# A change to a kernel

A Trainium2 kernel in raw Bass. Each change is traced through the code before it is run; then its result is given, and at the end why.

## The inputs

From the reference program:

~~~python
kernel_name = 'mk_gnn_preln_d2_gnn_r32_a3cde5'
~~~

The reference program's inputs, by name, type and shape:

~~~text
x: float32 [3125, 128]
src: int32 [100000]
dst: int32 [100000]
edge_weight: float32 [100000]
L0_gnn_ln1_g: float32 [128]
L0_gnn_ln1_b: float32 [128]
L0_gnn_W_head: float32 [128, 128]
L0_gnn_W_tail: float32 [128, 128]
L0_gnn_W_ent: float32 [128, 128]
L0_gnn_attn: float32 [1, 8, 16]
L0_gnn_ln2_g: float32 [128]
L0_gnn_ln2_b: float32 [128]
L0_gnn_W_ff1: float32 [512, 128]
L0_gnn_b_ff1: float32 [512]
L0_gnn_W_ff2: float32 [128, 512]
L0_gnn_b_ff2: float32 [128]
L1_gnn_W0: float32 [128, 128]
L1_gnn_b0: float32 [128]
L1_gnn_W1: float32 [128, 128]
L1_gnn_b1: float32 [128]
L1_gnn_W2: float32 [128, 128]
L1_gnn_b2: float32 [128]
~~~

## The kernel

This version passes the check below. Parts that the changes do not touch are left out, as marked.

~~~python
from contextlib import ExitStack
import concourse.bass as bass
from concourse import mybir
F32 = mybir.dt.float32
BF16 = mybir.dt.bfloat16
I32 = mybir.dt.int32
ALU = mybir.AluOpType
ACT = mybir.ActivationFunctionType
AX = mybir.AxisListType
P = 128
N_NODES = 3125
N_EDGES = 100000
F = 128
BN = 125
NB = N_NODES // BN
HEADS, HD = 8, 16
D_FF = 4 * F
FFC = D_FF // P
HOPS, ALPHA, SLOPE, EPS = 5, 0.15, 0.2, 1e-5
LAYERS = 3
TILES = -(-N_EDGES // P)
CHUNKS = 16
ITEM_COUNT = N_EDGES // P + NB
G = 4
SLOTS = 4
PER_ITER = G * SLOTS
ITEMS = -(-ITEM_COUNT // PER_ITER) * PER_ITER
ITERS = ITEMS // PER_ITER
GROUPS = ITERS * SLOTS
CI = ITEMS // CHUNKS
L = CI * P
GB = -(-GROUPS // P)
KB = -(-ITEMS // P)
BANK = 512
BPB = BANK // F
BANKS = -(-NB // BPB)
BIG = 1e30
EVEN = BN // 16 * 16
EVEN_TILES = TILES // 16 * 16
PAD_ITEMS = ITEMS - ITEM_COUNT
FULL_ITERS = ITERS - PAD_ITEMS
assert PAD_ITEMS < CI and CI == ITERS
AHEAD = SLOTS - 1
TABLES = HOPS - 1
WN = 5
WINDOWS = N_NODES // WN
WPB = BN // WN
WIN_ITEM_COUNT = N_EDGES // P + WINDOWS
BG = 4
BSLOTS = SLOTS // 2
BUILD_HOPS = HOPS - 1
KW = -(-WIN_ITEM_COUNT // P)
WIN_ITEMS = KW * P
BUILD_ITERS = WIN_ITEMS // (BUILD_HOPS * BSLOTS * BG)
CELL = NB * WN
assert CELL == BN
ROW = P
WIN_SPARE = BSLOTS * BG
RING = 5
assert 1 < FULL_ITERS < BUILD_ITERS < ITERS and SLOTS == 2 * BSLOTS and BG * NB * WN <= BANK
assert WINDOWS * WN == N_NODES and WPB * WN == BN and BUILD_ITERS * BUILD_HOPS * BSLOTS * BG == WIN_ITEMS
NEXT_BANK = (5, 6, 5, 6, 7)
assert NB % RING == 0 and len(NEXT_BANK) == RING
KEY = 32
assert KEY > NB
ROUND = 1.5 * 2.0 ** 23
PROJ = [(q // 2 * BANKS + q % 2 * BPB, min(NB, q // 2 * BANKS + (BPB if q % 2 == 0 else BANKS))) for q in range(7)]
assert PROJ[0][0] == 0 and PROJ[-1][1] == NB and all(p[1] == q[0] for p, q in zip(PROJ, PROJ[1:])) and 2 * BPB - 1 == BANKS
SCANS = 4
EXP_PARTS = 3
RADIX_BITS = 6
RADIX = 1 << RADIX_BITS
SORT_PASSES = 2
assert N_NODES + BN < RADIX ** SORT_PASSES
W_SUMS = (NB + 1) * F
MASKS = 10
ON_PE = 2
PE_CHUNK = CHUNKS - ON_PE
SPLIT = 3
KEY_BASE = 0x3000
REP = 4
assert PER_ITER == CHUNKS and ITEMS % CHUNKS == 0 and CHUNKS * HEADS == P and NB * BN == N_NODES
assert W_SUMS + NB + 1 <= BANKS * BANK and BANKS < 8
def bank_buckets(k):
    return k * BPB, min(NB, (k + 1) * BPB)
PARTS = ((0, (BANKS + 1) // 2), ((BANKS + 1) // 2, BANKS))
def part_buckets(part):
    return part[0] * BPB, min(NB, part[1] * BPB)
def gnn_stack(nc, a, out):
    ctx = ExitStack()
    with ctx:
        def sb(name, shape, dt=F32):
            return ctx.enter_context(nc.sbuf_tensor(name, shape, dt))
        def sem(name):
            return ctx.enter_context(nc.semaphore(name))
        def dram(name, shape, dt=F32):
            return nc.dram_tensor(name, shape, dt, kind="Internal").ap()
        tab_he = dram("tab_he", (P * NB, 2 * F))
        edge_fe = dram("edge_fe", (P, ITEMS, F))
        tab_f = dram("tab_f", (P * NB, F))
        FIELDS = ("src", "dst", "edge_weight")
# ... lines 102 to 112 left out
        ps = ctx.enter_context(nc.psum_tensor("ps", [P, 8 * BANK], F32))
        def bank(k, n=BANK):
            return ps[:, k * BANK:k * BANK + n]
# ... lines 116 to 127 left out
        iota_bn = iota_p[:, 0:BN]
# ... lines 129 to 166 left out
        picks = sb("picks", [P, ON_PE, NB, P], BF16)
        src_row = sb("src_row", [P, ON_PE, P], BF16)
        node_key = sb("node_key", [P, NB, REP], BF16)
# ... lines 170 to 172 left out
        U = sb("U", [P, 3 * L])
# ... lines 174 to 176 left out
        KEY_MAIN = L - P
# ... lines 178 to 180 left out
        def part(n):
            at[0] += n
            assert at[0] <= 3 * L
            return U[:, at[0] - n:at[0]]
# ... lines 185 to 198 left out
        hot = hot_flat.rearrange("p (s g f) -> p s g f", s=SLOTS, g=G)
# ... lines 200 to 214 left out
        def sort_part(*shape):
            n = shape[0] if len(shape) == 1 else shape[0] * shape[1]
            sort_at[0] += n
            assert sort_at[0] <= 2 * NB * F
            v = U[:, sort_at[0] - n:sort_at[0]]
            return v if len(shape) == 1 else v.rearrange("p (t c) -> p t c", c=shape[1])
# ... lines 221 to 246 left out
        def gap_part(s_, j, n):
            gap_at[0] += s_ * j * n
            return gap_f[:, gap_at[0] - s_ * j * n:gap_at[0]].rearrange("p (s j n) -> p s j n", s=s_, j=j)
# ... lines 250 to 258 left out
        def cells_of(u):
            return ring[u][0:BN].rearrange("p (w n) -> p w n", n=ROW)[:, :, 0:CELL].rearrange(
                "p w (b d) -> p w b d", b=NB)
        turned_q = hot_flat[:, 0:RING * BN].rearrange("p (u n) -> p u n", n=BN)
        def split_of(b0, b1):
            return split_low[:, b0:b1] if b1 <= 16 else split_high[:, b0 - 16:b1 - 16]
        def rest_of(k):
            b0, b1 = bank_buckets(k)
            return rest[0:BN, k % SLOTS, 0:(b1 - b0) * F].rearrange("p (b f) -> p b f", f=F)
        src_keys = sem("src_keys")
        srcs_out = sem("srcs_out")
        src_row_in = [sem(f"src_row_in{t}") for t in range(ON_PE)]
        picks_made = [sem(f"picks_made{t}") for t in range(ON_PE)]
        picks_out = [sem(f"picks_out{t}") for t in range(ON_PE)]
# ... lines 273 to 279 left out
        gaps_ready = sem("gaps_ready")
        spots_ready = sem("spots_ready")
# ... lines 282 to 356 left out
        got = [sem(f"got{k}") for k in range(SLOTS)]
        got_first = [sem(f"got_first{k}") for k in range(SLOTS)]
        got_second = [sem(f"got_second{k}") for k in range(SLOTS)]
# ... lines 360 to 365 left out
        gcn_done = sem("gcn_done")
        msgs_ready = sem("msgs_ready")
        groups_done = sem("groups_done")
        step_link = sem("step_link")
# ... lines 370 to 393 left out
        ff1_out = sem("ff1_out")
        ff2_done = sem("ff2_done")
        ff2_out = sem("ff2_out")
        x_again = sem("x_again")
        x_used = sem("x_used")
        y_out = sem("y_out")
        def staged_before(s):
            return GROUPS + AHEAD + (s - 1) * GROUPS
        def got_at(s, r, k, r0):
            each = G if s == 0 else G - 2
            before = 0 if s == 0 else G * ITERS + (G - 2) * ITERS * (s - 1)
            if k < SLOTS - 1:
                return r * (16 * each) + 16 * (before + each)
            assert s == 0
            if r0 < FULL_ITERS:
                return r * (16 * each) + 16 * each
            return r * (16 * (each - 1)) + 16 * (FULL_ITERS + each - 1)
        def led_at(s, r):
            return r * 16 + 16 * (ITERS * (s - 1) + 1)
        def picked_before(s):
            return (s - 1) * ITERS
        def cut(*at):
            return list(zip(at[:-1], at[1:]))
        def msgs_before(s):
            return GROUPS + 1 + (GROUPS + s * GROUPS if s else 0)
        def msgs_of(s):
            return 1 if s else 2
        def item_of(r, k, ahead=0):
            return r * PER_ITER + (k + ahead) * G
        def win_item(s, r, u, j=0):
            return r * (BSLOTS * BG) + ((s - 1) * BUILD_ITERS * BSLOTS * BG + u * BG + j)
        def steps_before(s):
            return (s - 1) * BUILD_ITERS * BSLOTS
        WIN_COUNT_AT, WIN_GATHER_AT, WIN_ROWS_AT, WIN_TURN_AT, WIN_OUT_AT = 8, 14, 22, 26, 31
        KEY_LOAD_AT, KEY_AT, KEY_AT2 = 33, 38, 40
        KEY_PER_ITER = CHUNKS // 4
        WHY_BOUNDED = "a count of the NB bounds at or below the item"
        WHY_WINDOWS = "a window or a spare row after them"
        def buckets_of(pe, i):
            _, b = nc.values_load_multi_w_load_instructions(bucket_row[0:1, bass.ds(i, G)], engines=(pe.engine,),
                                                            min_val=0, max_val=NB,
                                                            skip_runtime_bounds_check_because=WHY_BOUNDED)
            return b
        def proj_view(q, col):
            k, n = q % 2 * BPB, PROJ[q][1] - PROJ[q][0]
            return ps[0:BN, k * BANK:(k + n) * BANK].rearrange("p (k n) -> p k n", n=BANK)[:, :, col * F:(col + 1) * F]
        def turned_rows(v):
            return ps[:, (4, 6, 0)[v] * BANK:(4, 6, 0)[v] * BANK + KB * P]
        def nodes_of(table):
            return table.rearrange("(b p) f -> p b f", p=BN)
        def rows_of(table):
            return table.rearrange("(p b) f -> p b f", p=P)
        LOADS = 3 + 3 + LAYERS + 6 + LAYERS
        block = ctx.enter_context(nc.Block())
        @block.sync
        def _(sp):
# ... lines 450 to 490 left out
            for t in range(ON_PE):
                sp.sem_inc(picks_out[t], 16)
            sp.wait_ge(table_ready, 1)
            sp.dma_start(rows_of(tab_he[:, 0:F]), na).then_inc(table_out, 16)
            sp.dma_start(rows_of(tab_he[:, F:2 * F]), x_sb).then_inc(table_out, 16)
            def load_src_row(r, t):
                sp.dma_start(src_row[:, t, :], item_src_d[bass.ds(r, 1), t, :].rearrange(
                    "o e -> (o e)").partition_broadcast(P)).then_inc(src_row_in[t], 16)
            sp.wait_ge(srcs_out, 16 * steps)
            for t in range(ON_PE):
                load_src_row(0, t)
            for r0, r1 in cut(0, WIN_OUT_AT, FULL_ITERS, ITERS):
                if r0 == WIN_OUT_AT:
                    sp.wait_ge(win_known, 1)
                    sp.dma_start(win_d.rearrange("(k p) -> p k", p=P), win_f[:, 0, :],
                                 allow_slow_non_contiguous=True).then_inc(win_out, 16)
                    sp.wait_ge(win_cols, 4)
                    for n in range(3):
                        sp.dma_start(cols_d[:, n * WIN_ITEMS:(n + 1) * WIN_ITEMS].rearrange("p (k e) -> p k e", e=P),
                                     win_to[n]).then_inc(win_out, 16)
                with sp.Fori(r0, r1) as r:
                    for k in range(SLOTS):
                        sp.wait_ge(got[k], got_at(0, r, k, r0))
                        sp.dma_start(edge_fe[:, bass.ds(item_of(r, k), G), :],
                                     ga_wide[:, k, :, F:2 * F]).then_inc(stored[k], 16)
                        if k % 2:
                            t = k // 2
                            sp.wait_ge(picks_made[t], r + 1)
                            sp.dma_start(picks_d[bass.ds(r, 1), t].rearrange("o p n -> (o p) n"),
                                         picks[:, t].rearrange("p b e -> p (b e)")).then_inc(picks_out[t], 16)
                            load_src_row(r + 1, t)
            sp.wait_ge(shares_ready, EXP_PARTS)
            for k in range(SLOTS):
                sp.wait_ge(stored[k], 16 * (ITERS + (k == SLOTS - 1)))
            with sp.Fori(0, ITERS) as r:
                for k in range(SLOTS):
                    sp.wait_ge(groups_done, r * SLOTS + (k + 1))
# ... lines 528 to 552 left out
            def load_bucket(u, q):
                sp.dma_start(ring[u], buckets_d[:, bass.ds(q, 1), :].rearrange("p q c -> p (q c)")
                             ).then_inc(adj_in[u], 16)
# ... lines 556 to 582 left out
        def _(pool):
# ... lines 584 to 592 left out
            pool.iota(step5[:], pattern=[[WN, WPB]], base=WN - 1, channel_multiplier=-1,
                      allow_small_or_imprecise_dtypes=True).then_inc(masks_set, 1)
            pool.iota(node_key_i, pattern=[[BN, NB], [0, REP]], base=KEY_BASE, channel_multiplier=1).then_inc(masks_set, 1)
            pool.iota(win_it[:], pattern=[[P, KW]], base=0, channel_multiplier=1,
                      allow_small_or_imprecise_dtypes=True).then_inc(masks_set, 1)
# ... lines 598 to 626 left out
            def gather_pass(before, table, to, r0=0, r1=ITERS):
                with pool.Fori(r0, r1) as r:
                    for k in range(SLOTS):
                        pool.wait_ge(staged, r * SLOTS + (before + k + 1))
                        pool.sem_inc(begun, 1)
                        if table is tab_he:
                            here = G - (k == SLOTS - 1 and r0 >= FULL_ITERS)
                        else:
                            here = G - (k == SLOTS - 1) * ON_PE
                        for j in range(here):
                            landed = got if table is tab_he else (got_first, got_second, got, got)[j]
                            pool.indirect_dma_start(
                                to[:, k, j, :], None, table,
                                bass.IndirectOffsetOnAxis(ap=stage[:, k, j:j + 1], axis=0)).then_inc(landed[k], 16)
            pool.wait_ge(table_out, 2 * 16)
            gather_pass(0, tab_he, ga_wide, 0, WIN_GATHER_AT)
            pool.wait_ge(win_known, 1)
            for k in range(KW):
                pool.indirect_dma_start(win_all[:, k, :].bitcast(I32), None, tiles,
                                        bass.IndirectOffsetOnAxis(ap=win_t[:, k:k + 1], axis=0)).then_inc(win_rows_in, 16)
            for r0, r1 in cut(WIN_GATHER_AT, FULL_ITERS, ITERS):
                gather_pass(0, tab_he, ga_wide, r0, r1)
            links = [0]
            def chain(ins):
                links[0] += 1
                ins.then_inc(pool_link, 1)
                pool.wait_ge(pool_link, links[0])
            g = nc.gpsimd
# ... lines 655 to 659 left out
            chain(g.tensor_tensor(win_same[:, 1:], win_same[:, 1:],
                                  ones[:, 0:1].to_broadcast([P, WIN_ITEMS - 1]), ALU.add))
            chain(g.iota(spare0, pattern=[[1, WIN_SPARE]], base=WINDOWS, channel_multiplier=0,
                         allow_small_or_imprecise_dtypes=True))
            spares = spare0.unsqueeze(1).to_broadcast([1, WIN_ITEMS // WIN_SPARE, WIN_SPARE])
            of_steps = [x_.rearrange("o (i s) -> o i s", s=WIN_SPARE) for x_ in (wrow[0:1], wtmp, target[:])]
            chain(g.tensor_tensor(of_steps[1], of_steps[0], spares, ALU.subtract))
# ... lines 667 to 675 left out
        def _(act):
            def std(n, part=(0, BANKS)):
                c0, c1 = part_buckets(part)
                act.wait_ge(var_ready, n)
                nc.scalar.activation(stat[0:BN, 2, c0:c1], stat[0:BN, 1, c0:c1], ACT.Sqrt).then_inc(std_ready, 1)
            def turn_out(n, part):
                for k in range(*part):
                    b0, b1 = bank_buckets(k)
                    act.wait_ge(turned, n * BANKS + k + 1)
                    nc.scalar.copy(hT[:, b0 * BN:b1 * BN], bank(k, (b1 - b0) * BN)).then_inc(turned_out, 1)
            def stage_group(r, k, ahead=0):
                to = (k + ahead) % SLOTS
                nc.scalar.copy(stage[:, to, :], src_it[:, bass.ds(item_of(r, k, ahead), G)]).then_inc(staged, 1)
            def load_picks(r, t):
                act.dma_start(picks[:, t].rearrange("p b e -> p (b e)"),
                              picks_d[bass.ds(r, 1), t].rearrange("o p n -> (o p) n")).then_inc(picks_in[t], 16)
            def make_spots(s, r, k):
                for j in range(G):
                    ins = nc.scalar.activation(hot[:, k, j, :], iota_bn, ACT.Abs, scale=-1.0,
                                               bias=dloc[:, bass.ds(r * PER_ITER + (k * G + j), 1)])
                ins.then_inc(gaps_ready, 1)
                act.wait_ge(gaps_ready, r * SLOTS + ((s - 1) * GROUPS + k + 1))
                flat = hot[:, k].rearrange("p g f -> p (g f)")
                nc.scalar.activation(flat, flat, ACT.Relu, scale=-1.0, bias=ones[:, 0:1]).then_inc(spots_ready, 1)
            def copy_rows(s, r, t):
                act.wait_ge(rows_gathered, r * ON_PE + (picked_before(s) * ON_PE + t + 1))
                nc.scalar.copy(ga[:, SLOTS - 1, G - ON_PE + t], bank(7, F)).then_inc(rows_copied, 1)
            def first_groups(s):
                for k in range(SLOTS):
                    act.wait_ge(groups_done, s * GROUPS + (k + 1))
                    stage_group(0, k)
                for t in range(ON_PE):
                    load_picks(0, t)
            def stage_pass(s):
                for r0, r1 in cut(0, ITERS - 1, ITERS):
                    with act.Fori(r0, r1) as r:
                        for k in range(SLOTS):
                            if r1 < ITERS:
                                act.wait_ge(groups_done, r * SLOTS + (SLOTS + s * GROUPS + k + 1))
                                stage_group(r + 1, k)
                                if k % 2 == 0:
                                    load_picks(r + 1, k // 2)
                            if k == 1:
                                copy_rows(s, r, 1)
                            if r1 < ITERS:
                                make_spots(s, r + 1, k)
                                if k == SLOTS - 1:
                                    copy_rows(s, r + 1, 0)
            def split_table(n):
                for k in range(BANKS):
                    b0, b1 = bank_buckets(k)
                    act.wait_ge(sums_out, n * BANKS + k + 1)
                    nc.scalar.copy(split_of(b0, b1)[0:BN, :, 0, :], na[0:BN, b0:b1]).then_inc(high_ready, 1)
                make_spots(n + 1, 0, 0)
                for k in range(BANKS):
                    b0, b1 = bank_buckets(k)
                    act.wait_ge(rest_ready, n * BANKS + k + 1)
                    nc.scalar.copy(split_of(b0, b1)[0:BN, :, 1, :], rest_of(k)).then_inc(mid_ready, 1)
            for p0, p1 in ((0, EVEN), (EVEN, BN)):
                act.dma_start(h0[p0:p1], nodes_of(a["x"])[p0:p1]).then_inc(x_in, 16)
            loads = [(w_raw[:, k, :], a[n]) for k, n in enumerate(("L0_gnn_W_head", "L0_gnn_W_tail", "L0_gnn_W_ent"))]
            loads += [(ff1_raw[:], a["L0_gnn_W_ff1"].rearrange("(c p) f -> p c f", p=P)),
                      (ff2_raw[:], a["L0_gnn_W_ff2"]),
# ... lines 739 to 766 left out
                "p (k n) -> p k n", n=BANK)[:, :, 0:BN * G]).then_inc(item_degs_out, 1)
            act.wait_ge(logs_ready, 1)
            nc.scalar.activation(log_deg[0:BN], log_deg[0:BN], ACT.Ln).then_inc(logs_ready, 1)
            def score_groups(r0, r1):
                with act.Fori(r0, r1) as r:
                    for k in range(SLOTS):
                        act.wait_ge(hot_turned, r * SLOTS + (k + 1))
                        nc.scalar.copy(hot_t[:, k % 2], bank(k % 2)[0:BN].rearrange("p (g e) -> p g e", g=G)
                                       ).then_inc(hot_t_out, 1)
                        act.wait_ge(scores_done, r * SLOTS + (SLOTS + k))
                        act.wait_ge(stored[(k + AHEAD) % SLOTS], r * 16 + 16)
                        stage_group(r, k, AHEAD)
            score_groups(0, WIN_TURN_AT)
            for n in range(4):
                act.wait_ge(win_turned, n + 1)
                nc.scalar.copy(win_to[n], ps[:, 4 * BANK:4 * BANK + WIN_ITEMS].rearrange("p (k e) -> p k e", e=P)
                               ).then_inc(win_cols, 1)
            for r0, r1 in cut(WIN_TURN_AT, *range(KEY_LOAD_AT, KEY_LOAD_AT + 5), ITERS):
                if r0 == KEY_LOAD_AT:
                    act.wait_ge(key_out, 16 * (P // CHUNKS))
                    act.wait_ge(win_out, 64)
                if KEY_LOAD_AT <= r0 < KEY_LOAD_AT + 4:
# ... lines 789 to 807 left out
            for n in range(EXP_PARTS):
                nc.scalar.activation(bw[:, n * w:(n + 1) * w], bw[:, n * w:(n + 1) * w], ACT.Ln,
                                     scale=1.0 / (1.0 - ALPHA)).then_inc(sum_logs_ready, 1)
            for n in range(EXP_PARTS):
                act.wait_ge(shifted, EXP_PARTS + n + 1)
# ... lines 813 to 818 left out
            for s in range(1, HOPS):
                b0, b1 = part_buckets(PARTS[1])
                act.wait_ge(sums_out, s * BANKS)
                act.dma_start(rows_of(tab_f)[:, b0:b1], na[:, b0:b1]).then_inc(table_out, 16)
                for t in range(ON_PE):
                    act.wait_ge(picks_out[t], 16 * (ITERS + 1))
                first_groups(s)
                split_table(s - 1)
                for k in range(1, SLOTS):
                    make_spots(s, 0, k)
                copy_rows(s, 0, 0)
                stage_pass(s)
                if s == 1:
                    act.wait_ge(var_ready, 4)
                    nc.scalar.activation(dinv[0:BN], dinv[0:BN], ACT.Sqrt).then_inc(std_ready, 1)
            act.wait_ge(groups_done, SLOTS + HOPS * GROUPS)
            for p0, p1 in ((0, EVEN), (EVEN, BN)):
                act.dma_start(x_sb[p0:p1], nodes_of(a["x"])[p0:p1]).then_inc(x_again, 16)
            std(5, PARTS[0])
# ... lines 838 to 854 left out
            for n in range(LAYERS):
                with act.Fori(0, NB // RING) as r:
                    for u in range(RING):
                        act.wait_ge(conv_scaled, r * RING + (n * NB + u + 1))
                        nc.scalar.activation(turned_q[:, u, :], turned_q[:, u, :],
                                             ACT.Relu if n < LAYERS - 1 else ACT.Identity,
                                             bias=b_gcn[:, n:n + 1]).then_inc(conv_out, 1)
        @block.tensor
        def _(pe):
            def clear(banks):
                for k in banks:
                    nc.tensor.matmul(bank(k), zeros[:, 0:P], zeros[:], start=True, stop=False, skip_group_check=True)
            def sum_pass(s):
                for r0, r1 in ((0, BUILD_ITERS), (BUILD_ITERS, ITERS)) if s else ((0, ITERS),):
                    sum_groups(s, r0, r1, s > 0 and r0 == 0)
            def gather_rows(s, r, t, building):
                if building:
                    pe.wait_ge(acc_ready, r * BSLOTS + (steps_before(s) + t + 1))
                else:
                    pe.wait_ge(rows_copied, r * ON_PE + (picked_before(s) * ON_PE + t))
                pe.wait_ge(picks_in[t], r * 16 + 16 * (picked_before(s) + 1))
                for b in range(NB):
                    for n in range(SPLIT):
                        mm = nc.tensor.matmul(bank(7, F), picks[0:BN, t, b, :],
                                              split_of(b, b + 1)[0:BN, 0, n, :],
                                              start=(b == 0 and n == 0), stop=(b == NB - 1 and n == SPLIT - 1))
                mm.then_inc(rows_gathered, 1)
            def sum_groups(s, r0, r1, building):
# ... lines 883 to 886 left out
                with pe.Fori(r0, r1) as r:
                    for k in range(SLOTS):
# ... lines 889 to 892 left out
                            pe.wait_ge(prod_ready, r * BSLOTS + (steps_before(s) + u + 1))
                            pe.wait_ge(rows_copied, r * ON_PE + (picked_before(s) * ON_PE + u + 1))
                            for j in range(BG):
                                mm = nc.tensor.matmul(ps[:, 7 * BANK + j * CELL:7 * BANK + (j + 1) * CELL],
                                                      hot_p[:, u, j, :], prod[:, u, j, :], start=True, stop=True)
                            mm.then_inc(cell_sums, 1)
                        buckets = buckets_of(pe, item_of(r, k))
                        m = msgs_of(s)
                        if s:
                            pe.wait_ge(spots_ready, r * SLOTS + ((s - 1) * GROUPS + k + 1))
                        pe.wait_ge(msgs_ready, r * (m * SLOTS) + (msgs_before(s) + m * (k + 1)))
                        for j, b in enumerate(buckets):
                            if s == 1:
                                nc.tensor.matmul(ps[0:BN, bass.ds(b + W_SUMS, 1)], hot[:, k, j, :],
                                                 w_it[:, bass.ds(r * PER_ITER + (k * G + j), 1)],
                                                 start=False, stop=False, skip_group_check=True)
                            mm = nc.tensor.matmul(ps[0:BN, bass.ds(b * F, F)], hot[:, k, j, :], ga[:, k, j, :],
                                                  start=False, stop=False, skip_group_check=True)
                        mm.then_inc(groups_done, 1)
            def turn(n, rows_, part):
                pe.wait_ge(h_ready, len(PARTS) * n + PARTS.index(part) + 1)
                for k in range(*part):
                    b0, b1 = bank_buckets(k)
                    for b in range(b0, b1):
                        t = nc.tensor.transpose(bank(k)[:, (b - b0) * BN:(b - b0 + 1) * BN], rows_[0:BN, b, :],
                                                ident[0:BN, 0:BN])
                    t.then_inc(turned, 1)
# ... lines 920 to 971 left out
            for kb in range(GB):
                with pe.Fori(0, min(per_block, ITERS - kb * per_block)) as r:
                    for k in range(SLOTS):
                        pe.wait_ge(hots_ready, r * SLOTS + (kb * per_block * SLOTS + k + 1))
# ... lines 976 to 980 left out
            for k in range(GB * G):
                mm = nc.tensor.matmul(small[0:BN, 0:NB], item_deg[:, k // G, :, k % G], grp_hot[:, k, :],
                                      start=(k == 0), stop=(k == GB * G - 1))
            mm.then_inc(degs_ready, 1)
            pe.wait_ge(scaled, 1)
            pe.wait_ge(bucket_in, 16)
            def score_groups(r0, r1):
                with pe.Fori(r0, r1) as r:
                    for k in range(SLOTS):
                        pe.wait_ge(msgs_ready, r * SLOTS + (k + 1))
                        for j in range(G):
                            t = nc.tensor.transpose(bank(k % 2)[0:BN, j * P:(j + 1) * P], hot[:, k, j, :], ident[:])
                        t.then_inc(hot_turned, 1)
                        buckets = buckets_of(pe, item_of(r, k))
                        pe.wait_ge(hot_t_out, r * SLOTS + (k + 1))
                        pe.wait_ge(scores_done, r * SLOTS + (SLOTS + k - 1))
                        for j, b in enumerate(buckets):
                            mm = nc.tensor.matmul(bank(2 + k % 2)[:, j * F:(j + 1) * F], hot_t[:, k % 2, j, :],
                                                  nb_pad[0:BN, bass.ds(b, 1), :].rearrange("p b f -> p (b f)"),
                                                  start=True, stop=True)
                        mm.then_inc(tails_ready, 1)
            score_groups(0, WIN_COUNT_AT)
            pe.wait_ge(win_counted, 1)
            half = -(-NB // 2)
            nc.tensor.matmul(bank(4, half * WPB), ones[0:BN, :], win_tmp[0][0:BN, 0:half * WPB], start=True, stop=True)
            nc.tensor.matmul(bank(5, (NB - half) * WPB), ones[0:BN, :], win_tmp[0][0:BN, half * WPB:],
                             start=True, stop=True).then_inc(win_summed, 1)
            score_groups(WIN_COUNT_AT, WIN_TURN_AT)
            for n in range(4):
# ... lines 1010 to 1015 left out
                t.then_inc(win_turned, 1)
            score_groups(WIN_TURN_AT, ITERS)
            pe.wait_ge(scores_done, SLOTS + GROUPS)
            by_chunk = ex_it[:].rearrange("p (j c) h -> p j (c h)", c=CHUNKS)
            for n in range(-(-CI // BPB)):
# ... lines 1021 to 1082 left out
            def next_product(n, r, u):
                pe.wait_ge(conv_out, r * RING + (n * NB + u + 1))
                if n or u >= 2:
                    pe.wait_ge(next_out, r * RING + (n * NB + u - 1))
                nc.tensor.matmul(bank(NEXT_BANK[u], F)[0:BN], turned_q[:, u, :],
                                 w_gcn[:, n + 1, :] if n < LAYERS - 1 else ident[:],
                                 start=True, stop=True).then_inc(next_done, 1)
# ... lines 1090 to 1105 left out
        def _(dve):
            count = [0]
            def link(ins):
                count[0] += 1
                ins.then_inc(dve_link, 1)
                dve.wait_ge(dve_link, count[0])
            v = nc.vector
            def tt(to, x, y, op):
                link(v.tensor_tensor(to, x, y, op))
# ... lines 1115 to 1127 left out
            def over_f(x):
                return x.unsqueeze(2).to_broadcast([BN, x.shape[1], F])
            def over_nodes(k, n=NB):
                return rowvec[0:BN, k:k + 1, :].to_broadcast([BN, n, F])
            def onehots(to, r, k, ahead=0):
                return v.tensor_tensor(to[:, (k + ahead) % SLOTS],
                                       dloc[:, bass.ds(item_of(r, k, ahead), G)].unsqueeze(2).to_broadcast([P, G, BN]),
                                       iota_bn.unsqueeze(1).to_broadcast([P, G, BN]), ALU.is_equal)
            def message_pass(s):
                if s == 0:
                    first_hop()
                else:
                    for r0, r1 in cut(0, BUILD_ITERS, ITERS):
                        message_groups(s, r0, r1)
                dve.wait_ge(groups_done, SLOTS + (s + 1) * GROUPS)
            def build_factors(s, r, u):
                for j in range(BG):
                    i = win_item(s, r, u, j)
                    v.tensor_scalar(hot_p[:, u, j, :], iota_p[:], win_p[:, bass.ds(i, 1)], None, ALU.is_equal)
                    ins = v.tensor_scalar(prod[:, u, j, :], iota_bn, win_b[:, bass.ds(i, 1)], win_w[:, bass.ds(i, 1)],
                                          ALU.is_equal, ALU.mult)
                ins.then_inc(prod_ready, 1)
            def build_sums(s, r, u):
                dve.wait_ge(cell_sums, r * BSLOTS + (steps_before(s) + u + 1))
                dve.wait_ge(acc_out[u], r * (16 * BG) + 16 * BG * ((s - 1) * BUILD_ITERS + 1))
                for j in range(BG):
                    before = win_acc[:, u, j - 1, 0:CELL] if j else win_acc[:, (u - 1) % BSLOTS, BG - 1, 0:CELL]
                    ins = v.scalar_tensor_tensor(
                        out=win_acc[:, u, j, 0:CELL], in0=before,
                        scalar=win_same[:, bass.ds(win_item(s, r, u, j), 1)],
                        in1=ps[:, 7 * BANK + j * CELL:7 * BANK + (j + 1) * CELL], op0=ALU.mult, op1=ALU.add)
                    if j < BG - 1:
                        ins.then_inc(sum_link, 1)
                        dve.wait_ge(sum_link, r * (BSLOTS * (BG - 1)) + ((steps_before(s) + u) * (BG - 1) + j + 1))
                ins.then_inc(acc_ready, 1)
                dve.wait_ge(acc_ready, r * BSLOTS + (steps_before(s) + u + 2))
            def weigh(r, k):
                rows_ = ga[:, k].rearrange("p g (h d) -> p (g h) d", h=HEADS)
                by = ex_it[:, bass.ds(item_of(r, k), G), :].rearrange("p g h -> p (g h)").unsqueeze(2).to_broadcast(
                    [P, G * HEADS, HD])
                v.tensor_tensor(rows_, rows_, by, ALU.mult).then_inc(msgs_ready, 1)
            def first_hop():
                with dve.Fori(0, ITERS) as r:
                    for k in range(SLOTS):
                        dve.wait_ge(loaded[k], r * 16 + 16)
                        onehots(hot, r, k).then_inc(msgs_ready, 1)
                        weigh(r, k)
            def message_groups(s, r0, r1):
                with dve.Fori(r0, r1) as r:
                    for k in range(SLOTS):
                        dve.wait_ge(got_first[k], led_at(s, r))
                        dve.wait_ge(got_second[k], led_at(s, r))
                        if k < SLOTS - 1:
                            dve.wait_ge(got[k], got_at(s, r, k, r0))
                        else:
                            dve.wait_ge(rows_copied, r * ON_PE + (picked_before(s) * ON_PE + ON_PE))
                        weigh(r, k)
                        if r0 < BUILD_ITERS:
                            if k % 2:
                                build_sums(s, r, k // 2)
                            if k < BSLOTS:
                                build_factors(s, r, k)
            def split_table(n):
                def rests(k):
                    b0, b1 = bank_buckets(k)
                    dve.wait_ge(high_ready, n * BANKS + k + 1)
                    if k >= SLOTS:
                        dve.wait_ge(split_ready, n * BANKS + k - SLOTS + 1)
                    v.tensor_tensor(rest_of(k), na[0:BN, b0:b1], split_of(b0, b1)[0:BN, :, 0, :],
                                    ALU.subtract).then_inc(rest_ready, 1)
                def lows(k):
                    b0, b1 = bank_buckets(k)
                    dve.wait_ge(mid_ready, n * BANKS + k + 1)
                    v.tensor_tensor(split_of(b0, b1)[0:BN, :, 2, :], rest_of(k), split_of(b0, b1)[0:BN, :, 1, :],
                                    ALU.subtract).then_inc(split_ready, 1)
                for k in range(BANKS + 2):
                    if k < BANKS:
                        rests(k)
                    if k >= 2:
                        lows(k - 2)
            def sort_edges():
                sort_count = [0]
                def chain(ins):
                    sort_count[0] += 1
                    ins.then_inc(sort_link, 1)
                    dve.wait_ge(sort_link, sort_count[0])
                dve.wait_ge(sort_in, 32)
# ... lines 1215 to 1219 left out
                for n in range(SORT_PASSES):
# ... lines 1221 to 1233 left out
                    STEPS = 8 + 4 * (n == 0)
                    with dve.Fori(0, TILES) as r:
                        def step(ins):
                            steps[0] += 1
                            ins.then_inc(sort_link, 1)
                            dve.wait_ge(sort_link, r * STEPS + (before + steps[0]))
                        v.tensor_tensor(s_hot, s_iota, s_digit[:, bass.ds(r, 1)].to_broadcast([P, RADIX]),
                                        ALU.is_equal).then_inc(sort_hot, 1)
                        step(v.tensor_copy(s_move, edges[:, bass.ds(r, 1), :].rearrange("p t c -> p (t c)")))
                        dve.wait_ge(sort_prefix, r + (n * TILES + 1))
# ... lines 1244 to 1362 left out
            dve.sem_inc(table_ready, 1)
            link(v.tensor_copy(iota_g, iota_bn.unsqueeze(2).to_broadcast([P, BN, G])))
            link(v.tensor_copy(dloc_b, dloc[:]))
            with dve.Fori(0, ITERS) as r:
                for k in range(SLOTS):
                    dve.wait_ge(hots_used, r * SLOTS + (k + 1))
                    v.tensor_tensor(hot_b[:, k], dloc_b[:, bass.ds(item_of(r, k), G)].unsqueeze(1).to_broadcast([P, BN, G]),
                                    iota_g, ALU.is_equal).then_inc(hots_ready, 1)
            dve.wait_ge(degs_ready, 1)
            v.tensor_scalar(log_deg[0:BN], small[0:BN, 0:NB], 1.0, None, ALU.max).then_inc(logs_ready, 1)
            link(v.tensor_copy(deg_n[0:BN], small[0:BN, 0:NB]))
            dve.wait_ge(logs_ready, 2)
            link(v.tensor_scalar(log_deg[0:BN], log_deg[0:BN], 1.0 / HD, None, ALU.mult))
            v.tensor_tensor(nb_[0:BN, 0:NB], nb_[0:BN, 0:NB], over_f(log_deg[0:BN]), ALU.mult).then_inc(scaled, 1)
            attn_ps = bank(7, F)
            link(v.tensor_copy(attn_ps, rowvec[:, ATTN, :]))
            onehots(hot, 0, 0).then_inc(msgs_ready, 1)
            def reduce_scores(r, k):
                dve.wait_ge(step_link, r * (3 * SLOTS) + (3 * k + 3))
                v.tensor_reduce(ex_it[:, bass.ds(item_of(r, k), G), :],
                                ga_wide[:, k % SLOTS, :, 0:F].rearrange("p g (h d) -> p g h d", h=HEADS),
                                AX.X, ALU.add).then_inc(scores_done, 1)
            def make_picks(r, t):
                dve.wait_ge(src_row_in[t], r * 16 + 16)
                dve.wait_ge(picks_out[t], r * 16 + 16)
                by = [P, NB, P // REP, REP]
                v.tensor_tensor(picks[:, t].rearrange("p b (m q) -> p b m q", q=REP),
                                src_row[:, t].rearrange("p (m q) -> p m q", q=REP).unsqueeze(1).to_broadcast(by),
                                node_key[:].unsqueeze(2).to_broadcast(by), ALU.is_equal).then_inc(picks_made[t], 1)
            def score_groups(r0, r1):
                with dve.Fori(r0, r1) as r:
                    for k in range(SLOTS):
                        onehots(hot, r, k, 1).then_inc(msgs_ready, 1)
                        if k % 2 == 0:
                            make_picks(r, k // 2)
                        heads = ga_wide[:, k, :, 0:F]
                        dve.wait_ge(got[k], got_at(0, r, k, r0))
                        dve.wait_ge(tails_ready, r * SLOTS + (k + 1))
                        v.tensor_tensor(heads, heads, bank(2 + k % 2).rearrange("p (g f) -> p g f", g=G),
                                        ALU.mult).then_inc(step_link, 1)
                        if k or r0:
                            reduce_scores(r, k - 1)
                        dve.wait_ge(step_link, r * (3 * SLOTS) + (3 * k + 1))
                        v.scalar_tensor_tensor(out=heads, in0=heads, scalar=SLOPE, in1=heads, op0=ALU.mult,
                                               op1=ALU.max).then_inc(step_link, 1)
                        dve.wait_ge(step_link, r * (3 * SLOTS) + (3 * k + 2))
                        v.tensor_tensor(heads, heads, attn_ps.unsqueeze(1).to_broadcast([P, G, F]),
                                        ALU.mult).then_inc(step_link, 1)
            dve.wait_ge(srcs_out, 16 * (P // CHUNKS))
# ... lines 1412 to 1418 left out
            tt(before_deg, run_deg, deg_n[0:BN], ALU.subtract)
            tt(by_window[0:BN], deg_n[0:BN].unsqueeze(2).to_broadcast([BN, NB, WPB]),
               step5[0:BN].unsqueeze(1).to_broadcast([BN, NB, WPB]), ALU.mult)
            v.tensor_tensor(by_window[0:BN], by_window[0:BN], before_deg.unsqueeze(2).to_broadcast([BN, NB, WPB]),
                            ALU.add).then_inc(win_counted, 1)
            dve.wait_ge(win_summed, 1)
            half = -(-NB // 2) * WPB
            link(v.tensor_copy(ends_i.bitcast(I32)[:, 0:half], bank(4, half)))
            link(v.tensor_copy(ends_i.bitcast(I32)[:, half:], bank(5, WINDOWS - half)))
            link(v.tensor_scalar(ends_i.bitcast(I32), ends_i.bitcast(I32), P.bit_length() - 1, None,
                                 ALU.arith_shift_right))
            link(v.tensor_copy(ends_at, ends_i.bitcast(I32)))
            link(v.tensor_scalar(stat[:, 2, :], iota_bn[:, 0:NB], float(WPB), 1.0, ALU.mult, ALU.add))
            tt(by_window, by_window, stat[:, 2, :].unsqueeze(2).to_broadcast([P, NB, WPB]), ALU.add)
            tt(by_window, by_window, iota_bn[:, 0:WPB].unsqueeze(1).to_broadcast([P, NB, WPB]), ALU.add)
            for k in range(KW):
# ... lines 1435 to 1466 left out
            reduce_scores(ITERS - 1, SLOTS - 1)
            dve.wait_ge(scores_done, SLOTS + GROUPS)
            for k in range(SLOTS):
                dve.wait_ge(stored[k], 16 * (ITERS + (k == SLOTS - 1)))
            dve.sem_inc(key_free, 1)
            dve.wait_ge(score_out, -(-CI // BPB))
# ... lines 1473 to 1581 left out
            def add_loops(n, r, u):
                dve.wait_ge(adj_in[u % RING], r * 16 + 16 * (n * (NB // RING) + u // RING + 1))
                own = cells_of(u % RING)[:, :, bass.ds(r * RING + u, 1), :].rearrange("p w b d -> p w (b d)")
                v.tensor_tensor(own, own, ident[0:BN, 0:BN].rearrange("p (w d) -> p w d", d=WN),
                                ALU.add).then_inc(loops_in, 1)
            def scale_bucket(n, r, u):
                dve.wait_ge(conv_done, r * RING + (n * NB + u + 1))
                v.tensor_tensor(turned_q[:, u, :], bank(u, BN), dinv_row[:, bass.ds(r * (RING * BN) + u * BN, BN)],
                                ALU.mult).then_inc(conv_scaled, 1)
            def next_rows(n, r, u):
                dve.wait_ge(next_done, r * RING + (n * NB + u + 1))
                to = (na, nb_)[n % 2][0:BN, bass.ds(r * RING + u, 1), :].rearrange("p b f -> p (b f)")
                if n < LAYERS - 1:
                    ins = v.tensor_scalar(to, bank(NEXT_BANK[u], F)[0:BN], dinv[0:BN, bass.ds(r * RING + u, 1)], None,
                                          ALU.mult)
                else:
                    ins = v.tensor_tensor(to, bank(NEXT_BANK[u], F)[0:BN],
                                          h0[0:BN, bass.ds(r * RING + u, 1), :].rearrange("p b f -> p (b f)"), ALU.add)
                ins.then_inc(next_out, 1)
            for n in range(LAYERS):
                add_loops(n, 0, 0)
# ... lines 1603 to 1611 left out
_EDGE = {"src": 0, "dst": N_NODES + BN, "edge_weight": 0}
def kernel(**inputs):
# ... lines 1614 to 1618 left out
    for name, value in inputs.items():
# ... lines 1620 to 1623 left out
        args[name] = nc.dram_tensor("in_" + name, x.shape, mybir.dt.from_np(x.dtype), kind="ExternalInput").ap()
    out = nc.dram_tensor("out_0", (N_NODES, F), F32, kind="ExternalOutput").ap()
# ... lines 1626 to 1629 left out
~~~

## The check

Each version is built for the chip and then run in the instruction-level simulator with its race detector on. The run must end, and the outputs must be finite and agree with the reference within bounds. A version can fail by a data race, a semaphore race, a deadlock, NaN or inf, wrong values, a read of memory that it has not written, or a refusal by the build. The simulator fills memory that was never written with NaN and refuses most reads of bytes that still belong to an earlier tile.

## Change 1, to the kernel above

~~~diff
--- before.py
+++ after.py
@@ -415,7 +415,9 @@
         def cut(*at):
             return list(zip(at[:-1], at[1:]))
         def msgs_before(s):
-            return GROUPS + 1 + (GROUPS + s * GROUPS if s else 0)
+            return GROUPS + s * GROUPS if s else 0
+        def spots_before(s):
+            return GROUPS + 1 + (s - 1) * GROUPS
         def msgs_of(s):
             return 1 if s else 2
         def item_of(r, k, ahead=0):
@@ -689,13 +691,13 @@
             def load_picks(r, t):
                 act.dma_start(picks[:, t].rearrange("p b e -> p (b e)"),
                               picks_d[bass.ds(r, 1), t].rearrange("o p n -> (o p) n")).then_inc(picks_in[t], 16)
-            def make_spots(s, r, k):
+            def make_spots(before, r, k):
                 for j in range(G):
-                    ins = nc.scalar.activation(hot[:, k, j, :], iota_bn, ACT.Abs, scale=-1.0,
+                    ins = nc.scalar.activation(hot[:, k % SLOTS, j, :], iota_bn, ACT.Abs, scale=-1.0,
                                                bias=dloc[:, bass.ds(r * PER_ITER + (k * G + j), 1)])
                 ins.then_inc(gaps_ready, 1)
-                act.wait_ge(gaps_ready, r * SLOTS + ((s - 1) * GROUPS + k + 1))
-                flat = hot[:, k].rearrange("p g f -> p (g f)")
+                act.wait_ge(gaps_ready, r * SLOTS + (before + k + 1))
+                flat = hot[:, k % SLOTS].rearrange("p g f -> p (g f)")
                 nc.scalar.activation(flat, flat, ACT.Relu, scale=-1.0, bias=ones[:, 0:1]).then_inc(spots_ready, 1)
             def copy_rows(s, r, t):
                 act.wait_ge(rows_gathered, r * ON_PE + (picked_before(s) * ON_PE + t + 1))
@@ -718,7 +720,7 @@
                             if k == 1:
                                 copy_rows(s, r, 1)
                             if r1 < ITERS:
-                                make_spots(s, r + 1, k)
+                                make_spots(spots_before(s), r + 1, k)
                                 if k == SLOTS - 1:
                                     copy_rows(s, r + 1, 0)
             def split_table(n):
@@ -726,7 +728,7 @@
                     b0, b1 = bank_buckets(k)
                     act.wait_ge(sums_out, n * BANKS + k + 1)
                     nc.scalar.copy(split_of(b0, b1)[0:BN, :, 0, :], na[0:BN, b0:b1]).then_inc(high_ready, 1)
-                make_spots(n + 1, 0, 0)
+                make_spots(spots_before(n + 1), 0, 0)
                 for k in range(BANKS):
                     b0, b1 = bank_buckets(k)
                     act.wait_ge(rest_ready, n * BANKS + k + 1)
@@ -773,9 +775,11 @@
                         act.wait_ge(hot_turned, r * SLOTS + (k + 1))
                         nc.scalar.copy(hot_t[:, k % 2], bank(k % 2)[0:BN].rearrange("p (g e) -> p g e", g=G)
                                        ).then_inc(hot_t_out, 1)
+                        make_spots(0, r, k + 1)
                         act.wait_ge(scores_done, r * SLOTS + (SLOTS + k))
                         act.wait_ge(stored[(k + AHEAD) % SLOTS], r * 16 + 16)
                         stage_group(r, k, AHEAD)
+            make_spots(0, 0, 0)
             score_groups(0, WIN_TURN_AT)
             for n in range(4):
                 act.wait_ge(win_turned, n + 1)
@@ -825,7 +829,7 @@
                 first_groups(s)
                 split_table(s - 1)
                 for k in range(1, SLOTS):
-                    make_spots(s, 0, k)
+                    make_spots(spots_before(s), 0, k)
                 copy_rows(s, 0, 0)
                 stage_pass(s)
                 if s == 1:
@@ -899,7 +903,7 @@
                         buckets = buckets_of(pe, item_of(r, k))
                         m = msgs_of(s)
                         if s:
-                            pe.wait_ge(spots_ready, r * SLOTS + ((s - 1) * GROUPS + k + 1))
+                            pe.wait_ge(spots_ready, r * SLOTS + (spots_before(s) + k + 1))
                         pe.wait_ge(msgs_ready, r * (m * SLOTS) + (msgs_before(s) + m * (k + 1)))
                         for j, b in enumerate(buckets):
                             if s == 1:
@@ -987,7 +991,7 @@
             def score_groups(r0, r1):
                 with pe.Fori(r0, r1) as r:
                     for k in range(SLOTS):
-                        pe.wait_ge(msgs_ready, r * SLOTS + (k + 1))
+                        pe.wait_ge(spots_ready, r * SLOTS + (k + 1))
                         for j in range(G):
                             t = nc.tensor.transpose(bank(k % 2)[0:BN, j * P:(j + 1) * P], hot[:, k, j, :], ident[:])
                         t.then_inc(hot_turned, 1)
@@ -1376,25 +1380,27 @@
             v.tensor_tensor(nb_[0:BN, 0:NB], nb_[0:BN, 0:NB], over_f(log_deg[0:BN]), ALU.mult).then_inc(scaled, 1)
             attn_ps = bank(7, F)
             link(v.tensor_copy(attn_ps, rowvec[:, ATTN, :]))
-            onehots(hot, 0, 0).then_inc(msgs_ready, 1)
             def reduce_scores(r, k):
                 dve.wait_ge(step_link, r * (3 * SLOTS) + (3 * k + 3))
                 v.tensor_reduce(ex_it[:, bass.ds(item_of(r, k), G), :],
                                 ga_wide[:, k % SLOTS, :, 0:F].rearrange("p g (h d) -> p g h d", h=HEADS),
                                 AX.X, ALU.add).then_inc(scores_done, 1)
-            def make_picks(r, t):
-                dve.wait_ge(src_row_in[t], r * 16 + 16)
-                dve.wait_ge(picks_out[t], r * 16 + 16)
-                by = [P, NB, P // REP, REP]
-                v.tensor_tensor(picks[:, t].rearrange("p b (m q) -> p b m q", q=REP),
-                                src_row[:, t].rearrange("p (m q) -> p m q", q=REP).unsqueeze(1).to_broadcast(by),
-                                node_key[:].unsqueeze(2).to_broadcast(by), ALU.is_equal).then_inc(picks_made[t], 1)
+            def make_picks(r, t, half):
+                if half == 0:
+                    dve.wait_ge(src_row_in[t], r * 16 + 16)
+                    dve.wait_ge(picks_out[t], r * 16 + 16)
+                b0, b1 = ((0, NB // 2), (NB // 2, NB))[half]
+                by = [P, b1 - b0, P // REP, REP]
+                ins = v.tensor_tensor(picks[:, t, b0:b1].rearrange("p b (m q) -> p b m q", q=REP),
+                                      src_row[:, t].rearrange("p (m q) -> p m q", q=REP).unsqueeze(1).to_broadcast(by),
+                                      node_key[:, b0:b1].unsqueeze(2).to_broadcast(by), ALU.is_equal)
+                if half:
+                    ins.then_inc(picks_made[t], 1)
             def score_groups(r0, r1):
                 with dve.Fori(r0, r1) as r:
                     for k in range(SLOTS):
-                        onehots(hot, r, k, 1).then_inc(msgs_ready, 1)
-                        if k % 2 == 0:
-                            make_picks(r, k // 2)
+                        dve.wait_ge(got[k], got_at(0, r, k, r0) - 16)
+                        make_picks(r, k // 2, k % 2)
                         heads = ga_wide[:, k, :, 0:F]
                         dve.wait_ge(got[k], got_at(0, r, k, r0))
                         dve.wait_ge(tails_ready, r * SLOTS + (k + 1))
~~~

### Trace

**Step 1. Hunks.**
- Counters: `msgs_before(s)` loses its `GROUPS + 1`, and `spots_before(s)` is new.
- `make_spots(before, r, k)`: takes a base count and uses `hot[:, k % SLOTS]`; touches `gaps_ready`, `spots_ready`, `dloc`.
- `stage_pass`, `split_table` and the hop prologue: pass `spots_before(...)`.
- ACT `score_groups`: adds `make_spots(0, r, k + 1)`, with `make_spots(0, 0, 0)` before the loops.
- PE `sum_groups`: the `spots_ready` base changes. PE `score_groups`: waits on `spots_ready` in place of `msgs_ready`.
- DVE: the score-phase one-hots go. `make_picks` is split into halves 0:12 and 12:25 of `NB`. A wait on `got[k]` at `got_at(0, r, k, r0) - 16` is added.

**Step 2. Constants.** `ITEM_COUNT` = 781 + 25 = 806, `PER_ITER` = 16, `ITERS` = 51, `ITEMS` = 816, `GROUPS` = 204, `PAD_ITEMS` = 10, `FULL_ITERS` = 41.

**Step 3. Do the counts still agree?** The score phase now gives 1 + 204 = 205 spots. `spots_before(1)` = 205, `spots_before(2)` = 409. Hop 1 makes 204 more: 1 in `split_table`, 3 in the prologue, 50 × 4 in `stage_pass`. PE in hop 1 waits for 206 first and 409 last, which fits.

For `msgs_ready`, hop 0 starts at 0 and adds 2 per group, so PE waits `r * 8 + 2 * (k + 1)`, last 408. `msgs_before(1)` = 408 and `msgs_before(2)` = 612, as one per group follows. These close.

**Step 4. Does `make_spots` wait for its own Abs?** The first call waits `gaps_ready` >= 1. The call for r = 0, k + 1 = 1 waits for 2; r = 25, k + 1 = 3 waits for 100 + 4 = 104; r = 50, k + 1 = 4 waits for 205. Each equals the calls made so far, and only ACT increments it. Relu therefore reads finished gaps. 1 - |d| clipped at 0 is 1 for equality and 0 for other integers, so the one-hots are equal to the old ones.

**Step 5. Is `dloc` read out of range?** At r = 50, k + 1 = 4 the columns are 816 to 819. The removed `onehots(hot, r, k, 1)` read `item_of(50, 3, 1)` = 816, length 4: the same columns. No byte is newly read.

**Step 6. Are `dloc` and `hot` ready for the first ACT call?** ACT has passed `logs_ready` >= 1, which DVE posts after `link(v.tensor_copy(dloc_b, dloc[:]))` and after `degs_ready`. So `dloc` exists, and PE has finished the degree matmuls. What shares bytes with `hot_flat` is partly left out; no conflict can be read from the printed lines.

**Step 7. Is a slot of `hot` overwritten while PE reads it?** ACT writes slot (k + 1) % 4 after `hot_turned` >= `r * SLOTS + (k + 1)`. PE has then transposed group k and, by order of completion of its matmuls, every earlier group, including k - 3, the last user of that slot. PE reads group k + 1 only after `spots_ready` reaches k + 2. At the wrap, r = 3, k = 3 writes slot 0 for r = 4, whose wait is 4 × 4 + 1 = 17; spots made are 17. The order is complete.

**Step 8. Does the ACT-PE circle close?** PE needs spot 1, made before the loop. ACT needs `hot_turned` 1, then copies and makes spot 2 before it waits for `scores_done`. PE's group 1 can therefore transpose. No wait in that chain points forward.

**Step 9. First hop against the last spot.** ACT writes slot 0 once more at r = 50, k = 3. DVE's `onehots(hot, 0, 0)` of hop 0 comes after work that needs ACT's later logarithms (`sum_logs_ready`). The DVE waits lie in left-out lines, so this rests on what is unseen; the printed ACT order places the spot before those logarithms.

**Step 10. Did the removed `msgs_ready` order anything else?** It followed the copy into `attn_ps` (bank 7). PE in this phase writes banks 0 to 5 in the printed lines, and `scaled` precedes its start. DVE orders its own copy by `link`. Nothing is lost there.

**Step 11. The halves of `make_picks`.** At r = 0, k = 0, DVE waits for `src_row_in[0]` >= 16 and `picks_out[0]` >= 16 (SP's `sem_inc`), then writes buckets 0:12. At k = 1 it writes 12:25 and posts `picks_made[0]` = 1. Slots k = 2, 3 do t = 1. SP reads at k odd for t = k // 2 after `picks_made[t]` >= r + 1. The next `load_src_row` comes after both halves. Half 0 carries no increment, but it precedes half 1 on the strictly FIFO Vector queue, with many dependent waits between. Shapes: [P, 12 or 13, 32, 4] on all three operands. This closes.

**Step 12. Who meets the new `got` wait?** Quoted: `dve.wait_ge(got[k], got_at(0, r, k, r0) - 16)`. For s = 0, k < 3, `each` = 4, so `got_at` = `r * 64 + 64` and the new value is `r * 64 + 48`: 48 at r = 0, 1648 at r = 25, 3248 at r = 50. For k = 3 from r0 >= 41 it is `r * 48 + 16 * 44 - 16`: also one gather short.

In `gather_pass`, with `table is tab_he`, `landed = got`, so the four indirect DMAs j = 0..3 all do `.then_inc(landed[k], 16)` on the one `got[k]`. Pool issues them with no wait in between. All four are in flight together, 64 in total, and the wait is for 48.

Does anything order those increments? The Trainium skill's DMA page says issue on one queue does not order completion, and that two DMAs in flight on one semaphore let the later one's early engine increments fill the count. So 48 can be reached by j = 0, 1, 2, or by 1, 2, 3, or by parts of all four. Different increments can meet this wait.

**Step 13. Does a printed wait already take part of a shared count?** `got[k]` elsewhere waits for the whole group; `table_out` for both DMAs; `win_out` for 64, all four; `acc_out[u]` for multiples of 16 × `BG`. In later hops the gathers j = 0 and j = 1 get `got_first` and `got_second`, one semaphore each. The partial count is new here.

**Step 14. Does the loose wait harm data?** After it, `make_picks` reads `src_row` and `node_key`, not `ga_wide`; the `heads` product still waits for the full `got_at`. So values are not at risk, and no data race follows. The wait merely paces DVE. It also cannot hang: none of the group's gathers needs the picks that DVE makes after its wait.

**Step 15. Forecast.** Counts, slots and ranges hold. The one fault found is the wait at one gather short of a group, ambiguous between four unordered increments, met at the first trip of the DVE score loop. A race detector that checks semaphore waits should report it as a semaphore race, although the data stay safe. The doubt is whether it treats gathers issued on one Pool queue as ordered. The riskiest access otherwise is ACT's early write to `hot`, closed by `act.wait_ge(hot_turned, r * SLOTS + (k + 1))`.

Verdict before the run: it fails with a semaphore race (chance of passing: 24 in 100).

### Result

The version failed with a semaphore race.

~~~text
SemaphoreRace: DVE (I-10136) waits for semaphore $204 got0 >= 48, which can be met by Pool (I-1088) (incremented it to 16), Pool (I-1091) (incremented it to 32), Pool (I-1094) (incremented it to 48) and also by Pool (I-1091) (incremented it to 32), Pool (I-1094) (incremented it to 48), Pool (I-1097) (incremented it to 64): on hardware the wait may pass after either.
~~~

## Trying a fix

Step 12 found it: Pool I-1088, I-1091, I-1094 and I-1097 are the four gathers on `got0`, and DVE's I-10136 is the wait for 48, the line ending `- 16`. The repair waits for all 64 before `make_picks`, keeping the pacing; no other printed wait slips so.

~~~diff
--- before.py
+++ after.py
@@ -1400,8 +1400,7 @@
                 with dve.Fori(r0, r1) as r:
                     for k in range(SLOTS):
-                        dve.wait_ge(got[k], got_at(0, r, k, r0) - 16)
+                        dve.wait_ge(got[k], got_at(0, r, k, r0))
                         make_picks(r, k // 2, k % 2)
                         heads = ga_wide[:, k, :, 0:F]
-                        dve.wait_ge(got[k], got_at(0, r, k, r0))
                         dve.wait_ge(tails_ready, r * SLOTS + (k + 1))
                         v.tensor_tensor(heads, heads, bank(2 + k % 2).rearrange("p (g f) -> p g f", g=G),
~~~

The full count needs every gather of the group, so only one set of increments meets it. No hang is added: all of a group's gathers follow one `staged` wait, and none needs the picks that DVE makes after its wait. The product still follows the full count. What remains is a second fault hidden by the first, likeliest over bytes of `hot` shared in left-out lines or its last spot. Passing is likely. Chance of passing: 85 in 100.

The patched version passed the check.

The run confirms that waiting for the group's full count removes the race and that nothing hidden shows in the check; the patched version was not run on a chip. The fault is cured with more order than needed. "keeping the pacing" is not exact: `make_picks`, which reads no gathered row, now starts after the last gather too, so the overlap with that gather is given up.

## Why change 1 failed

A wait for part of a count of DMA increments races when a further increment is ordered neither after the wait nor after the increments it counted. A gather's packets may be spread over several DMA engines, and across engines nothing orders the last gather behind the others. Before the change `make_picks` did not wait for the gathers of its own group, and every printed wait on `got[k]` took all of the group's gathers that add to it.

A chip would likely be unharmed (not run): the product on `ga_wide` still follows the full count.

The trace in hindsight. The forecast was right. Steps 12 and 14 decided it and hold: the count is ambiguous, and the data stay safe. Recounted, 806 items, 51 trips, 204 groups, 205 spots, 1648 at r = 25, 3248 at r = 50, and 16 × 44 - 16 for the short last group agree. Steps 6, 9 and part of 10 rested on left-out lines. Step 15's doubt, whether gathers on one Pool queue count as ordered, is settled: the checker treats their increments as unordered. The patched version leaves the new `make_spots` calls and the halved `make_picks` standing and passes, which supports steps 3 to 11 without testing each alone.

To carry over. When a change adds a wait for at least a count, list every increment of that semaphore that the wait does not count; if one is ordered neither after the wait nor after the increments that it counted, the wait names no particular transfer.
